# A change to a kernel

A Trainium2 kernel in Tile for eight cores. Each change is traced through the code before it is run; then its result is given, and at the end why.

## The inputs

From the reference program:

~~~python
kernel_name = 'mk_perceiver_d1_seqx_r2_4ba89f'
~~~

The reference program's inputs, by name, type and shape, before any split over the cores:

~~~text
x: bfloat16 [2, 512, 512]
ctx_1024: bfloat16 [2, 8192, 512]
L0_attn_Wq: bfloat16 [512, 512]
L0_attn_Wkv: bfloat16 [512, 128]
L0_attn_Wo: bfloat16 [512, 512]
L0_attn_norm_w: bfloat16 [512]
L0_attn_norm_b: bfloat16 [512]
L0_attn_out_norm_w: bfloat16 [512]
L0_attn_out_norm_b: bfloat16 [512]
L0_ffn_router_w: bfloat16 [8, 512]
L0_ffn_w_gate: bfloat16 [8, 1024, 512]
L0_ffn_w_up: bfloat16 [8, 1024, 512]
L0_ffn_w_down: bfloat16 [8, 512, 1024]
~~~

## The kernel

This version passes the check below.

~~~python
import random
from contextlib import ExitStack
import concourse.bass as bass
from concourse import mybir
F32 = mybir.dt.float32
F16 = mybir.dt.float16
BF16 = mybir.dt.bfloat16
U32 = mybir.dt.uint32
ACT = mybir.ActivationFunctionType
ALU = mybir.AluOpType
AX = mybir.AxisListType
GROUPS = [list(range(8))]
EPS = 1e-5
NF = 8
TRIALS = 300
TICK = 3.41333
WAIT = {"PE": 0, "DVE": 0, "ACT": 0, "POOL": 0, "SP": 0.0}
class View:
    def __init__(self, tile, region=None, n=0, chain=()):
        self.tile, self.region, self.n, self.chain = tile, region, n, chain
    def __getitem__(self, idx):
        if self.region is not None:
            return View(self.tile, self.region, self.n, self.chain + (("__getitem__", (idx,), {}),))
        idx = idx if isinstance(idx, tuple) else (idx,)
        region, n = [], 1
        for d, size in enumerate(self.tile.shape):
            i = idx[d] if d < len(idx) else slice(None)
            r = range(size)[i] if isinstance(i, slice) else range(i, i + 1)
            region.append((r[0], r[-1] + 1))
            if d:
                n *= len(r)
        return View(self.tile, region, n, (("__getitem__", (idx,), {}),))
    def __getattr__(self, name):
        if name.startswith("__"):
            raise AttributeError(name)
        def call(*a, **k):
            n = self.n
            if name == "broadcast_to":
                n = 1
                for v in a[0][1:]:
                    n *= v
            return View(self.tile, self.region, n, self.chain + ((name, a, k),))
        return call
    def real(self):
        v = self.tile.get()
        for name, a, k in self.chain:
            v = getattr(v, name)(*a, **k)
        return v
class LazyTile:
    def __init__(self, pool, shape, dtype, name, bufs, tag):
        self.pool, self.shape, self.dtype, self.name, self.bufs, self.tag = pool, list(shape), dtype, name, bufs, tag
        self.handle, self.log, self.ops = None, [], []
    def get(self):
        if self.handle is None:
            kw = {} if self.bufs is None else {"bufs": self.bufs}
            self.handle = self.pool.pool.tile(self.shape, self.dtype, name=self.name, **kw)
        return self.handle
class LazyPool:
    def __init__(self, prog, pool, bufs, psum=False):
        self.prog, self.pool, self.bufs, self.psum, self.tags = prog, pool, bufs, psum, {}
    def tile(self, shape, dtype, name, bufs=None):
        t = LazyTile(self, shape, dtype, name, bufs, self.tags.setdefault(name, []))
        lane = self.prog.lane if name in ("r", "m") or self.prog.lane == 9 else 0
        t.line = self.tags.setdefault((name, lane), [])
        t.line.append(t)
        t.limit = bufs or self.bufs
        t.tag.append(t)
        return View(t)
class Op:
    def __init__(self, eng, fn, dur, group, after=0.0):
        self.eng, self.fn, self.dur, self.group, self.after = eng, fn, dur, group, after
        self.preds, self.tiles, self.alts = {}, [], [(eng, fn, dur, None)]
def is16(v):
    return v.tile.dtype in (BF16, F16) and not v.tile.pool.psum
class Prog:
    def __init__(self):
        self.ops, self.group, self.lane = [], 0, 0
    def add(self, eng, fn, dur, reads, writes, after=0.0):
        op = Op(eng, fn, dur, self.group, after)
        i = len(self.ops)
        for v, w in [(v, False) for v in reads] + [(v, True) for v in writes]:
            t = v.tile
            region = None if t.pool.psum else v.region
            for region2, w2, j in t.log:
                if (w or w2) and j != i and (region is None or all(a < d and c < b for (a, b), (c, d) in zip(region, region2))):
                    op.preds[j] = max(op.preds.get(j, 0.0), 1.0 if w and not w2 and self.ops[j].after else 0.0)
            t.log.append((region, w, i))
            if not t.ops or t.ops[-1] != i:
                t.ops.append(i)
            if t not in op.tiles:
                op.tiles.append(t)
        self.ops.append(op)
        return op
    def order(self, bump):
        ops = self.ops
        succ = [[] for _ in ops]
        for i, op in enumerate(ops):
            for j in op.preds:
                succ[j].append(i)
        path = [0.0] * len(ops)
        for op in ops:
            op.dur = min(alt[2] for alt in op.alts)
        for i in range(len(ops) - 1, -1, -1):
            path[i] = ops[i].dur + ops[i].after + max([path[k] + 0.15 for k in succ[i]], default=0.0)
        key = [(op.group, -path[i] - bump[i], i) for i, op in enumerate(ops)]
        count, chosen, columns = {}, [None] * len(ops), {}
        left = [len(op.preds) for op in ops]
        ready_at = [0.0] * len(ops)
        pend = {e: set() for e in ("PE", "DVE", "ACT", "POOL", "SP")}
        for i, op in enumerate(ops):
            if not left[i]:
                for alt in op.alts:
                    pend[alt[0]].add(i)
        free = dict.fromkeys(pend, 9.0)
        free["SP"] = 9.8
        done, start, table = 0, [None] * len(ops), None
        opened, live, seen, fin = {}, {}, {}, {}
        sp_next = [i for i, op in enumerate(ops) if op.eng == "SP"][::-1]
        while done < len(ops):
            best = None
            for e, cand in pend.items():
                picks = []
                for i in cand:
                    op = ops[i]
                    if e == "SP" and i != sp_next[-1]:
                        continue
                    t0 = max(ready_at[i], free[e])
                    ok = True
                    for t in op.tiles:
                        if t.handle is None and id(t) not in opened:
                            tag = id(t.tag)
                            if t.line[seen.get(id(t.line), 0)] is not t or len(live.setdefault(tag, set())) >= t.limit:
                                ok = False
                                break
                            t0 = max(t0, fin.get(tag, 0.0))
                    if not ok:
                        continue
                    if e == "ACT" and op.alts[0][3] not in (None, table):
                        t0 += 1.28
                    if len(op.alts) > 1:
                        ends = {n: max(t0 if n == e else ready_at[i], free[n]) + d for n, _, d, _ in op.alts}
                        if min(ends, key=ends.get) != e:
                            continue
                    picks.append((t0, key[i], i, e))
                if not picks:
                    continue
                pick = min(picks)
                end = pick[0] + next(alt[2] for alt in ops[pick[2]].alts if alt[0] == e)
                soon = [p for p in picks if p[1] < pick[1] and p[0] - pick[0] < WAIT[e] * (end - p[0])]
                if soon:
                    pick = min(soon, key=lambda p: p[1])
                if best is None or pick[0] < best[0]:
                    best = pick
            if best is None:
                return float("inf"), start, chosen
            t0, _, i, e = best
            op = ops[i]
            alt = next(alt for alt in op.alts if alt[0] == e)
            op.eng, op.fn, op.dur, op_table = chosen[i] = alt
            for t in op.tiles:
                if id(t) not in opened:
                    tag = id(t.tag)
                    opened[id(t)] = True
                    seen[id(t.line)] = seen.get(id(t.line), 0) + 1
                    live.setdefault(tag, set()).add(id(t))
            dur = op.dur
            if e == "ACT":
                table = op_table or table
            elif e == "PE":
                tick = int(t0 / TICK)
                streak = 0
                while columns.get(tick - 1 - streak, 0) >= 3060 and streak < 2:
                    streak += 1
                dur = max(0.025, op_table * (0.000835, 0.000417, 0.000514)[streak])
                end_tick = int((t0 + dur) / TICK)
                columns[end_tick] = columns.get(end_tick, 0) + op_table
            start[i] = t0
            free[op.eng] = t0 + dur
            end = t0 + dur
            for alt in op.alts:
                pend[alt[0]].discard(i)
            if op.eng == "SP":
                sp_next.pop()
            for k in succ[i]:
                o = ops[k]
                lat = op.after or (0.0 if op.eng == o.eng == "PE" else 0.13 if op.eng == o.eng else 0.2)
                if o.preds[i]:
                    lat = o.preds[i]
                ready_at[k] = max(ready_at[k], end + lat)
                left[k] -= 1
                if not left[k]:
                    for alt in o.alts:
                        pend[alt[0]].add(k)
            for t in op.tiles:
                count[id(t)] = count.get(id(t), len(t.ops)) - 1
                if count[id(t)] == 0:
                    tag = id(t.tag)
                    live[tag].discard(id(t))
                    fin[tag] = max(fin.get(tag, 0.0), end + 0.18)
            done += 1
        length = max(start[i] + alt[2] + ops[i].after for i, alt in enumerate(chosen))
        return length, start, chosen
    def search(self):
        rnd = random.Random(1)
        n = len(self.ops)
        best_bump = [0.0] * n
        best = self.order(best_bump)
        for trial in range(TRIALS):
            bump = list(best_bump)
            if trial % 2:
                a = rnd.randrange(n)
                v = rnd.uniform(-30, 30)
                for i in range(a, min(n, a + rnd.randrange(1, 40))):
                    bump[i] += v
            else:
                for _ in range(rnd.randrange(1, 30)):
                    bump[rnd.randrange(n)] += rnd.uniform(-20, 20)
            new = self.order(bump)
            if new[0] <= best[0]:
                best, best_bump = new, bump
        return best
    def issue(self):
        _, start, chosen = self.search()
        for i in sorted(range(len(start)), key=lambda i: (start[i], i)):
            chosen[i][1]()
def views(x):
    return [v for v in x if isinstance(v, View)]
def real(x):
    return x.real() if isinstance(x, View) else x
class Engine:
    def __init__(self, prog, name, eng):
        self.prog, self.name, self.eng = prog, name, eng
    def plan(self, m, *a, **k):
        outs = views([a[0]] if a else []) + views([k[x] for x in ("out", "accum_out") if x in k])
        ins_ = views(a[1:]) + views([v for n, v in k.items() if n not in ("out", "accum_out")])
        n, table = outs[0].n, None
        if self.name == "PE":
            dur, table = max(0.025, n * 0.00051), n
        elif self.name == "DVE":
            if m in ("tensor_reduce", "bn_stats", "max", "max_index"):
                n = max(v.n for v in ins_)
            fast = all(is16(v) for v in outs + [v for v in ins_ if v.n > 1])
            if m in ("tensor_copy", "tensor_scalar"):
                rate = 0.25 if fast else 0.5 if all(v.tile.dtype in (BF16, F16) for v in outs + ins_) else 1.0
            elif m == "tensor_tensor":
                rate = 0.5 if fast else 1.0
            else:
                rate = 1.0
            dur = 0.07 + n * 0.00104 * rate + (0.06 if m == "scalar_tensor_tensor" else 0.0)
            if m == "tensor_scalar" and ins_[0].tile.pool.psum:
                dur += 0.07
        elif self.name == "ACT":
            dur = 0.045 + n * 0.0009 + (0.09 if "accum_out" in k else 0.0)
            if m == "activation":
                f = k["func"]
                if not isinstance(k.get("scale", 1.0), float) and n < 128:
                    dur = 0.29
                table = "gelu" if f == ACT.Gelu_apprx_tanh else "exp" if f in (ACT.Exp, ACT.Tanh) else None
        elif k.get("op") == ALU.pow:
            dur = 0.35 + 0.16 * n
        else:
            dur = 0.03 + n * (0.0009 if m == "memset" else 0.0021)
        eng = self.eng
        def fn():
            getattr(eng, m)(*[real(x) for x in a], **{n_: real(v) for n_, v in k.items()})
        return (self.name, fn, dur, table), ins_, outs
    def __getattr__(self, m):
        if m.startswith("__"):
            raise AttributeError(m)
        return lambda *a, **k: either(self.prog, self.plan(m, *a, **k))
def either(prog, *plans):
    op = prog.add(*plans[0][0][:1], None, 0.0, *plans[0][1:])
    op.alts = [p[0] for p in plans]
    op.dur = min(p[0][2] for p in plans)
    return op
def input_shard_spec():
    al = ("core_a", "core_b", "hbm")
    return {
        "ctx_1024": (None, al, None),
        "L0_ffn_w_gate": (None, al, None),
        "L0_ffn_w_up": (None, al, None),
        "L0_ffn_w_down": (None, None, al),
    }
def kernel(tc, ins, outs):
    nc = tc.nc
    x, ctx = ins["x"], ins["ctx_1024"]
    out = outs[0]
    prog = Prog()
    pe, dve, act, pool = (Engine(prog, n, e) for n, e in
                          (("PE", nc.tensor), ("DVE", nc.vector), ("ACT", nc.scalar), ("POOL", nc.gpsimd)))
    with (
        tc.sbuf_pool(name="cst", bufs=1) as cst_,
        tc.sbuf_pool(name="wk", bufs=2) as wk_,
        tc.sbuf_pool(name="sm", bufs=2) as sm_,
        tc.psum_pool(name="ps", bufs=1) as ps_,
    ):
        cst, wk, sm = LazyPool(prog, cst_, 1), LazyPool(prog, wk_, 2), LazyPool(prog, sm_, 2)
        ps = LazyPool(prog, ps_, 1, psum=True)
        def copy(out, in_):
            either(prog, act.plan("copy", out=out, in_=in_), dve.plan("tensor_copy", out=out, in_=in_))
        def sbuf_tt(**k):
            either(prog, dve.plan("tensor_tensor", **k), pool.plan("tensor_tensor", **k))
        def load(out, in_, us, transpose=False, late=1.3):
            f = nc.sync.dma_start_transpose if transpose else nc.sync.dma_start
            return prog.add("SP", lambda: f(out=real(out), in_=real(in_)), us, [], [out], after=late)
        crossed = []
        def send(dst, src, sem, us, **how):
            def fn():
                c = cc[0]
                inc = c.remote_dma_broadcast_einops(dst.real(), src.real(), remote_sem=S[sem], **how)
                c.wait_inc(S[sem], inc, acquire=[dst.real()])
            op = prog.add("POOL", fn, 0.06, [src], [dst], after=us + (2.0 if sem < 4 else 1.3))
            op.preds[opened[0]] = 0.0
            return op
        def send_all(parts, sem, us):
            def fn():
                c = cc[0]
                inc = sum(c.remote_dma_broadcast_einops(d.real(), v.real(), remote_sem=S[sem], **how) for d, v, how in parts)
                c.wait_inc(S[sem], inc, acquire=[d.real() for d, _, _ in parts])
            op = prog.add("POOL", fn, 0.1, [v for _, v, _ in parts], [d for d, _, _ in parts], after=us + 1.1)
            op.preds[opened[0]] = 0.0
        def G():
            return ps.tile([128, 512], F32, name="g", bufs=3)
        def PO():
            return ps.tile([128, 512], F32, name="po", bufs=2)
        def RT(shape=(128, 512), dt=F32):
            return ps.tile(list(shape), dt, name="r", bufs=2)
        def MT(shape=(128, 512), dt=F32):
            return ps.tile(list(shape), dt, name="m", bufs=1)
        xn = [cst.tile([128, 4, 512], BF16, name=f"xn{b}") for b in range(2)]
        cn = [[cst.tile([128, 4, 512], BF16, name=f"cn{b}{c}") for c in range(2)] for b in range(2)]
        ctxT = [[cst.tile([128, 4, 512], BF16, name=f"ctxT{c}" if b == 0 else f"ctxT1{c}") for c in range(2)] for b in range(2)]
        for k in range(4):
            load(xn[0][:, k, :], x[0, k * 128:(k + 1) * 128, :], 0.39)
        xs = cst.tile([128, 512], BF16, name="xs")
        transposes = []
        pid = []
        def load_own(b):
            def fn():
                if not pid:
                    pid.append(nc.sync.partition_id())
                nc.sync.dma_start(out=xs[0:64].real(), in_=x[b, bass.ds(pid[0] * 64, 64), :])
            prog.add("SP", fn, 0.4, [], [xs[0:64]], after=1.5)
        def load_ctxT(b, c):
            transposes.append(load(ctxT[b][c][:], ctx[b, c * 512:(c + 1) * 512, :], 1.87, True))
        def load_cn(b, c):
            load(cn[b][c][:], ctx[b, c * 512:(c + 1) * 512, :].rearrange("(k p) d -> p k d", p=128), 1.57)
        for c in range(2):
            load_ctxT(0, c)
            load_cn(0, c)
        load(xn[1][:], x[1].rearrange("(k p) d -> p k d", p=128), 1.57)
        xT = [cst.tile([128, 4, 512], BF16, name="xT", bufs=2) for b in range(2)]
        transposes.append(load(xT[1][:], x[1], 1.87, True))
        load_ctxT(1, 0)
        load_ctxT(1, 1)
        wgT = cst.tile([128, 4, 1024], BF16, name="wgT")
        wuT = cst.tile([128, 4, 1024], BF16, name="wuT")
        for t, n, c in ((wgT, "gate", 0), (wgT, "gate", 1), (wuT, "up", 0)):
            w_ = ins["L0_ffn_w_" + n][c * 4:(c + 1) * 4].rearrange("e f d -> (e f) d")
            transposes.append(load(t[:, :, c * 512:(c + 1) * 512], w_, 1.87, True))
        warm = cst.tile([128, 512], BF16, name="warm")
        dve.memset(warm[:], 0.0)
        idb = cst.tile([128, 128], BF16, name="idb")
        idf = cst.tile([128, 128], F32, name="idf")
        for t in (idb, idf):
            pool.memset(t[:], 1.0)
            pool.affine_select(out=t[:], in_=t[:], compare_op=ALU.is_equal, fill=0.0, base=0,
                               pattern=[[-1, 128]], channel_multiplier=1)
        mhalf = cst.tile([128, 4], F32, name="mhalf")
        pool.memset(mhalf[:], -0.5)
        idh = cst.tile([128, 128], F16, name="idh")
        pool.tensor_copy(out=idh[:], in_=idf[:])
        onesh = cst.tile([128, 128], F16, name="onesh")
        nw = cst.tile([128, 4], F32, name="nw")
        nb = cst.tile([128, 4], F32, name="nb")
        rwT = cst.tile([128, 4, 8], BF16, name="rwT")
        csr = cst.tile([128, 8], F32, name="csr")
        def warmup(n):
            t = G()
            for i in range(n):
                pe.matmul(t[:], warm[:, 0:128], warm[:], start=True, stop=True)
        def stats(src, eps1, mul, n):
            st = sm.tile([64, 6], F32, name="st" + n)
            dve.bn_stats(out=st[:], in_=src)
            mv = sm.tile([64, 2], F32, name="mv" + n)
            dve.bn_aggr(out=mv[:], in_=st[:])
            r = sm.tile([64, 1], F32, name="r" + n)
            dve.tensor_scalar(out=r[:], in0=mv[:, 1:2], scalar1=mul, scalar2=eps1, op0=ALU.mult, op1=ALU.add)
            pool.tensor_tensor(out=r[:], in0=r[:], in1=mhalf[0:64, 0:1], op=ALU.pow)
            return mv, r
        recv = [cst.tile([128, 4, 2, 512], BF16, name=f"recv{b}") for b in range(2)]
        kva = [cst.tile([68, 4, 8, 16], F16, name=f"kva{b}") for b in range(2)]
        vv = [cst.tile([128, 4, 64], F16, name=f"vv{b}") for b in range(2)]
        hsa = [cst.tile([128, 2, 8, 2, 64], BF16, name=f"hsa{b}") for b in range(2)]
        wba = [[recv[b][:, 2 * i:2 * i + 2].rearrange("p a h f -> p (a h f)").bitcast(F16)
                .rearrange("p (r e t) -> p r e t", r=8, e=4) for i in range(2)] for b in range(2)]
        CUT = [(0, 2), (2, 3), (3, 4)]
        yr = [[cst.tile([128, j1 - j0, 8, 64], BF16, name=f"yr{b}{i}") for i, (j0, j1) in enumerate(CUT)] for b in range(2)]
        def fsrc(b, i):
            p, a0, a1 = ((0, 0, 2), (64, 0, 1), (64, 1, 2))[i]
            return recv[b][p:p + 64, a0:a1].rearrange("p a h f -> p (a h f)").rearrange("p (r f) -> p r f", r=8)
        fa = [[fsrc(b, i) for i in range(3)] for b in range(2)]
        nmd = cst.tile([128, 4, 128], F16, name="nmd")
        ones_col = cst.tile([128, 1], F16, name="ones_col")
        shared = [t[:] for t in recv + vv + hsa + yr[0] + yr[1]] + [t[0:64] for t in kva]
        rbm = [cst.tile([128, 2, 512], F32, name=f"rbm{b}") for b in range(2)]
        def prep_x(b, k):
            tp = ps.tile([128, 4, 128], BF16, name="r" if k % 2 or b else "po", bufs=2)
            for j in range(4):
                pe.transpose(tp[:, j, :], xn[b][:, k, j * 128:(j + 1) * 128], idb[:])
            copy(out=xT[b][:, :, k * 128:(k + 1) * 128], in_=tp[:])
        class Rows:
            def __init__(self, b):
                self.b = b
                self.mv = cst.tile([128, 4, 2], F32, name=f"mv4{b}")
                self.rf = cst.tile([128, 2, 4], F32, name=f"rf{b}")
                self.hl = cst.tile([128, 2, 2, 4], F16, name=f"hl{b}")
            def stats(self, k):
                st = sm.tile([128, 6], F32, name=f"sta{k}", bufs=1)
                dve.bn_stats(out=st[:], in_=xn[self.b][:, k, :])
                dve.bn_aggr(out=self.mv[:, k, :], in_=st[:])
            def rstd(self, a, b):
                r = self.rf[:, 0, a:b]
                dve.tensor_scalar(out=r, in0=self.mv[:, a:b, 1], scalar1=EPS, scalar2=None, op0=ALU.add)
                pool.tensor_tensor(out=r, in0=r, in1=mhalf[:, a:b], op=ALU.pow)
            def split(self):
                dve.tensor_tensor(out=self.rf[:, 1, :], in0=self.mv[:, :, 0], in1=self.rf[:, 0, :], op=ALU.mult)
                dve.tensor_copy(out=self.hl[:, 0], in_=self.rf[:])
                dve.tensor_tensor(out=self.hl[:, 1], in0=self.rf[:], in1=self.hl[:, 0], op=ALU.subtract)
            def bc(self, s):
                pb = ps.tile([128, 512], F32, name="r", bufs=2)
                for k in range(4):
                    for i in range(2):
                        pe.matmul(pb[:, k * 128:(k + 1) * 128], self.hl[:, i, s, k:k + 1].broadcast_to((128, 128)), idh[:],
                                  start=(i == 0), stop=(i == 1))
                copy(out=rbm[self.b][:, s, :], in_=pb[:])
        cs = [cst.tile([128, NF], F32, name=f"cs{b}") for b in range(2)]
        def colsum(b, f):
            act.activation(out=warm[:], in_=cn[b][f // 4][:, f % 4, :], func=ACT.Copy, scale=-1.0, accum_out=cs[b][:, f:f + 1])
        def prep1():
            r1 = Rows(1)
            for k in range(4):
                r1.stats(k)
            r1.rstd(0, 4)
            yield 6
            r1.split()
            yield 1
            r1.bc(0)
            r1.bc(1)
            yield 1
            tp = RT((128, 2, 4), BF16)
            for i, nme in enumerate(("norm_w", "norm_b")):
                pe.transpose(tp[:, i, :], rows[nme][:], idb[:4, :4])
            dve.tensor_copy(out=nw[:], in_=tp[:, 0, :])
            dve.tensor_copy(out=nb[:], in_=tp[:, 1, :])
            yield 1
            tp = RT((128, 4, 8), BF16)
            for k in range(4):
                pe.transpose(tp[:, k, :], rw[:, k * 128:(k + 1) * 128], idb[:8, :8])
            dve.tensor_copy(out=rwT[:], in_=tp[:])
            yield 2
            pc = RT((128, 8))
            for k in range(4):
                pe.matmul(pc[:], onesh[:], rwT[:, k, :], start=(k == 0), stop=(k == 3))
            dve.tensor_copy(out=csr[:], in_=pc[:])
            yield 0
        def weight_transposes():
            n_ = 0
            for n in ("up", "down"):
                for e in range(4 if n == "up" else 0, 8):
                    tp = ps.tile([128, 4, 128], BF16, name="g", bufs=3)
                    src = wnat[n, e // 4]
                    for j in range(4):
                        pe.transpose(tp[:, j, :], src[:, e % 4, j * 128:(j + 1) * 128], idb[:])
                    if n == "down":
                        o = wdT[e // 4][:, e % 4, :].rearrange("p (f j) -> p j f", j=4)
                    else:
                        o = wuT[:, :, e * 128:(e + 1) * 128]
                    copy(out=o, in_=tp[:])
                    n_ += 1
                    if n_ % 2 == 0:
                        yield
        pgs, gelus = {}, []
        POOL_F = ()
        GROUP1 = {0: 0, 1: 3}
        def gemms(b, s0):
            hT = cst.tile([128, NF, 512], F16, name="hT", bufs=2)
            po = {}
            xs = {}
            def gemm2(k, f):
                if f == 0:
                    po[k] = PO() if b == 1 or k < 2 else MT() if k == 2 else RT()
                pe.matmul(po[k][:], hT[:, f].rearrange("p (m k) -> p k m", k=4)[:, k], cn[b][f // 4][:, f % 4, :],
                          start=(f == 0), stop=(f == NF - 1))
            def send_part(k):
                pt = wk.tile([128, 2, 512], BF16, name=f"pt{k}", bufs=1)
                copy(out=pt[:, 0], in_=po[k][:])
                dve.tensor_tensor(out=pt[:, 1], in0=po[k][:], in1=pt[:, 0], op=ALU.subtract)
                send(recv[b][:, k], pt[:], s0 + k, 0.73, rearrange="R (S p) h f -> S (R p) h f")
            def scale(f, pg):
                u = wk.tile([128, 512], F32, name="u", bufs=4)
                dve.tensor_tensor(out=u[:], in0=pg[:], in1=rbm[b][:, 0, :], op=ALU.mult)
                xs[f] = u
            def act_mul(f):
                xx = wk.tile([128, 512], F16, name="xx", bufs=4)
                g = wk.tile([128, 512], F16, name="g", bufs=4)
                kw = dict(out=xx[:], in0=rbm[b][:, 1, :], scalar=cs[b][:, f:f + 1], in1=xs.pop(f)[:], op0=ALU.mult, op1=ALU.add)
                if b == 1 and f in POOL_F:
                    mc = wk.tile([128, 512], F32, name="th", bufs=2)
                    act.activation(out=mc[:], in_=rbm[b][:, 1, :], func=ACT.Identity, scale=cs[b][:, f:f + 1])
                    pool.tensor_tensor(out=xx[:], in0=kw["in1"], in1=mc[:], op=ALU.add)
                else:
                    dve.scalar_tensor_tensor(**kw)
                act.activation(out=g[:], in_=xx[:], func=ACT.Gelu_apprx_tanh)
                gelus.append(len(prog.ops) - 1)
                sbuf_tt(out=hT[:, f, :], in0=g[:], in1=xx[:], op=ALU.mult)
            def gemm1(b, f):
                pg = {3: MT, 4: RT}.get(f, G)() if b == 0 else G()
                for k in range(4):
                    pe.matmul(pg[:], ctxT[b][f // 4][:, k, (f % 4) * 128:(f % 4 + 1) * 128], xT[b][:, k, :],
                              start=(k == 0), stop=(k == 3))
                    if k == 1:
                        yield
                pgs[b, f] = pg
            LAG = 4
            NK = 4 if b == 0 else 2
            for f in range(NF):
                prog.group = GROUP1[b]
                if (b, f) not in pgs:
                    yield from gemm1(b, f)
                pg = pgs[b, f]
                colsum(b, f)
                scale(f, pg)
                act_mul(f)
                yield
                prog.group = (0, 3)[b]
                if f >= LAG:
                    for k in range(NK):
                        gemm2(k, f - LAG)
                        if k % 2:
                            yield
            prog.group = (0, 3)[b]
            if b == 0:
                rest = [(k, f) for f in (4, 5) for k in range(4)] + [(k, f) for k in range(4) for f in (6, 7)]
            else:
                rest = [(k, f) for f in range(NF - LAG, NF) for k in range(2)] + [(k, f) for k in range(2, 4) for f in range(NF)]
            for i, (k, f) in enumerate(rest):
                gemm2(k, f)
                if f == NF - 1:
                    send_part(k)
                if i % 2 == 1:
                    yield
        def wide(t, k):
            return t[:, k:k + 2].rearrange("p a t -> p (a t)")
        x2 = [cst.tile([64, 512], F32, name=f"x2{b}") for b in range(2)]
        z0 = cst.tile([128, 512], F16, name="z0")
        hs = cst.tile([128, 512], BF16, name="hs")
        dw = cst.tile([128, 8, 64], F16, name="dw")
        qTas = [cst.tile([68, 8, 64], F16, name=f"qTa{b}") for b in range(2)]
        zT = cst.tile([128, 5, 64], F16, name="zT")
        on = cst.tile([128, 5, 64], F16, name="on")
        oT = cst.tile([128, 5, 64], F16, name="oT")
        x2T = cst.tile([128, 9, 64], BF16, name="x2T")
        x2hl = cst.tile([128, 2, 512], BF16, name="x2hl")
        def clear(after):
            n = len(prog.ops)
            pool.memset(nmd[:], 0.0)
            pool.memset(ones_col[:], 1.0)
            pool.memset(onesh[:], 1.0)
            for b in range(2):
                pool.memset(kva[b][64:68], 1.0)
            for t in (xs, z0, zT, *qTas, on, oT, x2hl, x2T, hs, dw):
                part = t[:, t.tile.shape[1] - 1, :] if t.tile in (zT.tile, on.tile, oT.tile, x2T.tile) else t[64:t.tile.shape[0]]
                pool.memset(part, 0.0)
            pool.iota(iota8[:], pattern=[[1, 8]], base=0, channel_multiplier=0, allow_small_or_imprecise_dtypes=True)
            for op in prog.ops[n:]:
                op.preds[after] = 0.0
        def attention(b, s0):
            x1p = MT() if b == 0 else PO()
            for k in range(4):
                for h in range(2):
                    pe.matmul(x1p[:], sel[:, k:k + 2].rearrange("p k i a -> p (k i a)"), recv[b][:, k, h, :],
                              start=(k == 0 and h == 0), stop=False)
                if k >= 1 and k < 3:
                    yield 2
            pe.matmul(x1p[:], idb[:], xs[:], start=False, stop=True)
            mv, r = stats(x1p[0:64], EPS * EPS, 1.0 + EPS, f"b{b}")
            dve.tensor_scalar(out=z0[0:64], in0=x1p[0:64], scalar1=mv[:, 0:1], scalar2=r[:], op0=ALU.subtract, op1=ALU.mult)
            x1 = wk.tile([64, 512], F32, name="x1", bufs=1)
            copy(out=x1[:], in_=x1p[0:64])
            yield 5
            tz = RT((128, 4, 64))
            for k in range(4):
                pe.matmul(tz[:, k, :], z0[:, k * 128:(k + 1) * 128], idh[:, 0:64], start=True, stop=True)
            for k in range(4):
                either(prog, dve.plan("tensor_scalar", out=zT[:, k, :], in0=tz[:, k, :], scalar1=nw[:, k:k + 1],
                                      scalar2=nb[:, k:k + 1], op0=ALU.mult, op1=ALU.add),
                       act.plan("activation", out=zT[:, k, :], in_=tz[:, k, :], func=ACT.Identity, scale=nw[:, k:k + 1],
                                bias=nb[:, k:k + 1]))
            yield 3
            pk = MT((128, 2, 64))
            for k in range(4):
                pe.matmul(pk[:, 0, :], wkv[:, k, :], zT[:, k, :], start=(k == 0), stop=(k == 3))
            for k in range(4):
                pe.matmul(pk[:, 1, :], wide(zT, k), wkv[:, k, 64:128], start=(k == 0), stop=(k == 3))
            kk = wk.tile([64, 64], F16, name="kk", bufs=1)
            copy(out=kk[:], in_=pk[0:64, 0, :])
            vk = wk.tile([64, 64], F16, name="vk", bufs=1)
            copy(out=vk[:], in_=pk[0:64, 1, :])
            send_all([(kva[b][0:64], kk[:].rearrange("p (j t) -> p j t", j=4), dict(repeat="R p j t -> S p j R t")),
                      (vv[b][:], vk[:].rearrange_multi_partition("(j p) f -> j p f", j=4), dict(repeat="R j p f -> S (R p) j f"))],
                     s0, 0.36)
            qTa = qTas[b]
            pq = RT((128, 4, 64))
            for c in range(4):
                for k in range(4):
                    pe.matmul(pq[:, c, :], wq[:, k, c * 128:(c + 1) * 128], zT[:, k, :], start=(k == 0), stop=(k == 3))
            dve.tensor_scalar(out=qTa[0:64, 0::2, :], in0=pq[0:64], scalar1=0.125, scalar2=None, op0=ALU.mult)
            act.activation(out=qTa[0:64, 1::2, :], in_=pq[64:128], func=ACT.Copy, scale=0.125)
            xb = wk.tile([64, 512], F32, name="xb", bufs=1)
            sbuf_tt(out=xb[:], in0=x1[:], in1=onb[:], op=ALU.add)
            yield 5
            for hp in range(4):
                if hp == 2:
                    yield 2
                s = RT()
                pe.matmul(s[:], qTa[:, 2 * hp:2 * hp + 2, :].rearrange("p a t -> p (a t)"),
                          kva[b][:].rearrange("p j r t -> p (j r t)"), start=True, stop=True)
                dve.tensor_reduce(out=nmd[:, hp, 64 + hp:65 + hp], in_=s[:], axis=AX.X, op=ALU.max, negate=True)
            yield 3
            nmT = MT((128, 4, 128))
            for hp in range(4):
                pe.matmul(nmT[:, hp, :], nmd[:, hp, :], idh[:], start=True, stop=True)
            copy(out=qTa[64:68].rearrange("p (c a) t -> p c (a t)", c=4), in_=nmT[64:68])
            yield 2
            pav = MT((128, 4, 65))
            pj = []
            def scores(j):
                st = RT()
                pe.matmul(st[:], kva[b][:, j].rearrange("p r t -> p (r t)"),
                          qTa[:].rearrange("p h t -> p (h t)"), start=True, stop=True)
                p = wk.tile([128, 512], F16, name="p", bufs=4)
                act.activation(out=p[:], in_=st[:], func=ACT.Exp)
                pj.append(p)
            def av(j):
                for hp in range(4):
                    pe.matmul(pav[:, hp, 0:64], pj[j][:, hp * 128:(hp + 1) * 128], vv[b][:, j, :],
                              start=(j == 0 and hp == 0), stop=False, skip_group_check=True)
                    pe.matmul(pav[:, hp, 64:65], pj[j][:, hp * 128:(hp + 1) * 128], ones_col[:],
                              start=False, stop=(j == 3 and hp == 3), skip_group_check=True)
            scores(0)
            scores(1)
            yield 2
            scores(2)
            scores(3)
            av(0)
            yield 2
            av(1)
            av(2)
            yield 1
            av(3)
            rl = sm.tile([128, 4], F32, name="rl")
            dve.reciprocal(out=rl[:], in_=pav[:, :, 64])
            dve.tensor_tensor(out=on[:, 0:4], in0=pav[:, :, 0:64], in1=rl[:].unsqueeze(2).broadcast_to((128, 4, 64)), op=ALU.mult)
            yield 2
            to = RT((128, 4, 128))
            for hp in range(4):
                pe.matmul(to[:, hp, :], wide(on, hp), idh[:], start=True, stop=True)
            copy(out=oT[0:64, 0:4], in_=to[0:64, :, 0:64])
            copy(out=oT[64:128, 0:4], in_=to[0:64, :, 64:128])
            yield 2
            po = RT()
            for c in range(4):
                pe.matmul(po[:], wide(oT, c), wo[:, c, :], start=(c == 0), stop=(c == 3))
            mv, r = stats(po[0:64], EPS, 1.0, f"c{b}")
            t = wk.tile([64, 512], F32, name="t", bufs=1)
            dve.scalar_tensor_tensor(out=t[:], in0=po[0:64], scalar=mv[:, 0:1], in1=onw[:], op0=ALU.subtract, op1=ALU.mult)
            dve.scalar_tensor_tensor(out=x2[b][0:64], in0=t[:], scalar=r[:], in1=xb[:], op0=ALU.mult, op1=ALU.add)
            yield 4
        def router(b, s0, s1):
            copy(out=x2hl[0:64, 0], in_=x2[b][:])
            sbuf_tt(out=x2hl[0:64, 1], in0=x2[b][:], in1=x2hl[0:64, 0], op=ALU.subtract)
            th = MT((128, 8, 64))
            for h in range(2):
                for k in range(4):
                    pe.matmul(th[:, h * 4 + k, :], x2hl[:, h, k * 128:(k + 1) * 128], idb[:, 0:64], start=True, stop=True)
            mv, r = stats(x2[b][0:64], EPS, 1.0, f"d{b}")
            dve.tensor_scalar(out=hs[0:64], in0=x2[b][0:64], scalar1=mv[:, 0:1], scalar2=r[:], op0=ALU.subtract, op1=ALU.mult)
            copy(out=x2T[:, 0:8], in_=th[:])
            yield 3
            tb = RT((128, 4, 64))
            for k in range(4):
                pe.matmul(tb[:, k, :], hs[:, k * 128:(k + 1) * 128], idb[:, 0:64], start=True, stop=True)
            for i in range(2):
                hsb = wk.tile([128, 2, 64], BF16, name=f"hsb{i}", bufs=1)
                copy(out=hsb[:], in_=tb[:, 2 * i:2 * i + 2])
                send(hsa[b][:, i], hsb[:], s0 if i == 0 else s1, 0.73, repeat="R p k t -> S p R k t")
            pl = MT((128, 8))
            for k in range(8):
                pe.matmul(pl[:], wide(x2T, k), rwT[:, k % 4, :], start=(k == 0), stop=(k == 7))
            lg = sm.tile([64, 8], F32, name="lg")
            dve.scalar_tensor_tensor(out=lg[:], in0=csr[0:64], scalar=mv[:, 0:1], in1=pl[0:64], op0=ALU.mult, op1=ALU.subtract)
            dve.tensor_scalar(out=lg[:], in0=lg[:], scalar1=r[:], scalar2=-1.0, op0=ALU.mult, op1=ALU.mult)
            top = sm.tile([64, 8], F32, name="top")
            dve.max(out=top[:], in_=lg[:])
            ix = sm.tile([64, 8], U32, name="ix")
            dve.max_index(out=ix[:], in_max=top[:], in_values=lg[:])
            ixf = sm.tile([64, 2], F32, name="ixf")
            dve.tensor_copy(out=ixf[:], in_=ix[:, 0:2])
            S28 = (64, 2, 8)
            lg2 = lg[:].unsqueeze(1).broadcast_to(S28)
            tm2 = top[:, 0:2].unsqueeze(2).broadcast_to(S28)
            oh = sm.tile([64, 2, 8], F32, name="oh")
            dve.tensor_tensor(out=oh[:], in0=iota8[0:64].unsqueeze(1).broadcast_to(S28),
                              in1=ixf[:].unsqueeze(2).broadcast_to(S28), op=ALU.is_equal)
            d = sm.tile([64, 2, 8], F32, name="d")
            dve.tensor_tensor(out=d[:], in0=lg2, in1=tm2, op=ALU.subtract)
            e = sm.tile([64, 2, 8], F32, name="e")
            dve.tensor_scalar(out=e[:], in0=d[:], scalar1=0.0, scalar2=None, op0=ALU.min)
            act.activation(out=e[:], in_=e[:], func=ACT.Exp)
            fa_ = sm.tile([64, 2, 8], F32, name="fa_")
            dve.scalar_tensor_tensor(out=fa_[:], in0=lg2, scalar=-1.0, in1=tm2, op0=ALU.mult, op1=ALU.max)
            kp = sm.tile([64, 2, 8], F32, name="kp")
            dve.scalar_tensor_tensor(out=kp[:], in0=fa_[:], scalar=-0.02, in1=d[:], op0=ALU.mult, op1=ALU.is_le)
            dve.scalar_tensor_tensor(out=kp[:, 1], in0=oh[:, 0], scalar=1.0, in1=kp[:, 1], op0=ALU.is_lt, op1=ALU.mult)
            dve.tensor_tensor(out=e[:], in0=e[:], in1=kp[:], op=ALU.mult)
            sg = sm.tile([64, 2], F32, name="sg")
            dve.tensor_reduce(out=sg[:], in_=e[:], axis=AX.X, op=ALU.add)
            dve.tensor_scalar(out=sg[:], in0=sg[:], scalar1=2.0, scalar2=None, op0=ALU.mult)
            dve.reciprocal(out=sg[:], in_=sg[:])
            W = sm.tile([64, 8], F32, name="W")
            dve.tensor_scalar(out=W[:], in0=oh[:, 0], scalar1=sg[:, 0:1], scalar2=None, op0=ALU.mult)
            dve.scalar_tensor_tensor(out=W[:], in0=oh[:, 1], scalar=sg[:, 1:2], in1=W[:], op0=ALU.mult, op1=ALU.add)
            dve.tensor_tensor(out=dw[0:64], in0=idh[0:64, 0:64].unsqueeze(1).broadcast_to((64, 8, 64)),
                              in1=W[:].unsqueeze(2).broadcast_to((64, 8, 64)), op=ALU.mult)
            yield 5
            pw = RT()
            pe.matmul(pw[:], onesh[:], dw[:].rearrange("p e t -> p (e t)"), start=True, stop=True)
            for i in range(2):
                wb = wk.tile([128, 4, 64], F16, name=f"wb{i}", bufs=1)
                copy(out=wb[:].rearrange("p e t -> p (e t)"), in_=pw[:, i * 256:(i + 1) * 256])
                send(wba[b][i], wb[:], s0 + 1 + i, 1.46, repeat="R p e t -> S p R e t")
            yield 0
        def moe(b, s0):
            ha = cst.tile([128, 8, 512], BF16, name="hT", bufs=2)
            for e in range(8):
                pg, pu = G(), PO()
                for w_, p_ in ((wgT, pg), (wuT, pu)):
                    for k in range(4):
                        pe.matmul(p_[:].rearrange("p (r t) -> p r t", r=8), w_[:, k, e * 128:(e + 1) * 128],
                                  hsa[b][:, k // 2, :, k % 2, :], start=(k == 0), stop=(k == 3))
                        if k % 2:
                            yield
                th = wk.tile([128, 512], F32, name="th", bufs=2)
                act.activation(out=th[:], in_=pg[:], func=ACT.Tanh, scale=0.5)
                a = wk.tile([128, 512], F32, name="u", bufs=4)
                dve.scalar_tensor_tensor(out=a[:], in0=th[:], scalar=1.0, in1=pg[:], op0=ALU.add, op1=ALU.mult)
                m = wk.tile([128, 512], F32, name="m", bufs=2)
                dve.tensor_tensor(out=m[:], in0=a[:], in1=pu[:], op=ALU.mult)
                sbuf_tt(out=ha[:, e, :].rearrange("p (r t) -> p r t", r=8), in0=m[:].rearrange("p (r t) -> p r t", r=8),
                                   in1=wba[b][e // 4][:, :, e % 4, :], op=ALU.mult)
            for i, (j0, j1) in enumerate(CUT):
                prog.group += 0.1
                n = j1 - j0
                ys = wk.tile([128, 8, n, 64], BF16, name=f"ys{i}", bufs=1)
                py = [PO() if jj == 0 else G() for jj in range(n)]
                order = [(jj, e) for jj in range(n) for e in range(8)]
                for n_, (jj, e) in enumerate(order):
                    j = j0 + jj
                    pe.matmul(py[jj][:], wdT[e // 4][:, e % 4, j * 128:(j + 1) * 128], ha[:, e, :], start=(e == 0), stop=(e == 7))
                    if e == 7:
                        v = py[jj][:].rearrange("p (r t) -> p r t", r=8)
                        if n == 1:
                            act.copy(out=ys[:, 0:4, jj, :], in_=v[:, 0:4])
                            dve.tensor_copy(out=ys[:, 4:8, jj, :], in_=v[:, 4:8])
                        else:
                            copy(out=ys[:, :, jj, :], in_=v)
                send(yr[b][i][:], ys[:], s0 + i, 0.37 * n, rearrange="R p S j t -> S p j R t")
        ov = out.rearrange("b (r t) d -> b t r d", r=8)
        def home(b, s0):
            for i, (j0, j1) in enumerate(CUT):
                n = j1 - j0
                pz = RT((128, n * 128))
                for jj in range(n):
                    for R in range(0, 8, 2):
                        pe.matmul(pz[:, jj * 128:(jj + 1) * 128], yr[b][i][:, jj, R:R + 2, :].rearrange("p r t -> p (r t)"), idb[:], start=(R == 0), stop=(R == 6),
                                  skip_group_check=True)
                c_ = slice(j0 * 128, j1 * 128)
                prog.group += 0.01
                fo = wk.tile([64, n * 128], BF16, name=f"fo{i}", bufs=1)
                dve.tensor_tensor(out=x2[b][:, c_], in0=pz[0:64], in1=x2[b][:, c_], op=ALU.add)
                dve.tensor_tensor(out=fo[:], in0=pz[64:128], in1=x2[b][:, c_], op=ALU.add)
                send(fa[b][i], fo[:], s0 + i, 0.37 * n, repeat="R p f -> S p R f")
                prog.add("SP", lambda s_=fa[b][i], d_=ov[b][:, :, c_]: nc.sync.dma_start(out=d_, in_=s_.real()), 0.4, [fa[b][i]], [])
        cc, S = [None], []
        def open_collective():
            cc[0] = es.enter_context(tc.collective(replica_groups=GROUPS, shared_outs=[v.real() for v in shared], sems=30))
            S.extend(cc[0].sems)
        load_cn(1, 0)
        load_cn(1, 1)
        rows = {}
        for i, n in enumerate(["norm_w", "norm_b"]):
            t = cst.tile([4, 128], BF16, name=n + "r")
            load(t[:], ins["L0_attn_" + n].rearrange("(k p) -> k p", p=128), 0.2)
            rows[n] = t
        rw = cst.tile([8, 512], BF16, name="rw")
        load(rw[:], ins["L0_ffn_router_w"][:, :], 0.2)
        wkv = cst.tile([128, 4, 128], BF16, name="wkv")
        load(wkv[:], ins["L0_attn_Wkv"].rearrange("(k p) d -> p k d", p=128), 0.73)
        wq = cst.tile([128, 4, 512], BF16, name="wq")
        load(wq[:], ins["L0_attn_Wq"].rearrange("(k p) d -> p k d", p=128), 1.57)
        onw = cst.tile([64, 512], BF16, name="onw")
        load(onw[:], ins["L0_attn_out_norm_w"].rearrange("(o d) -> o d", o=1).broadcast_to((64, 512)), 0.2)
        onb = cst.tile([64, 512], BF16, name="onb")
        load(onb[:], ins["L0_attn_out_norm_b"].rearrange("(o d) -> o d", o=1).broadcast_to((64, 512)), 0.2)
        wo = cst.tile([128, 4, 512], BF16, name="wo")
        load(wo[:], ins["L0_attn_Wo"].rearrange("(k p) d -> p k d", p=128), 1.57)
        sel = cst.tile([128, 5, 16, 4], BF16, name="sel")
        pool.memset(sel[:], 0.0)
        selm = cst.tile([128, 16], F32, name="selm")
        iota8 = cst.tile([128, 8], F32, name="iota8")
        def run(gen):
            for _ in gen:
                pass
        prog.group = 0
        warmup(5)
        dummy = cst.tile([128, 1], F32, name="dummy")
        act.activation(out=dummy[:], in_=idf[:, 0:1], func=ACT.Gelu_apprx_tanh)
        dve.tensor_reduce(out=selm[:], in_=idf[:].rearrange("p (r i) -> p i r", r=8), axis=AX.X, op=ALU.add)
        for k in range(4):
            pool.tensor_copy(out=sel[:, k, :, k], in_=selm[:])
        r0 = Rows(0)
        for k in range(4):
            prep_x(0, k)
            r0.stats(k)
        r0.rstd(0, 4)
        pow0 = len(prog.ops) - 1
        r0.split()
        r0.bc(0)
        r0.bc(1)
        clear(pow0)
        load_own(0)
        opened = [len(prog.ops)]
        op = prog.add("POOL", open_collective, 0.3, [], [], after=4.5)
        for i, o in enumerate(prog.ops):
            if o in transposes:
                op.preds[i] = 0.0
        run(gemms(0, 0))
        prog.group = 1
        run(prep1())
        prog.group = 2
        run(attention(0, 4))
        load_own(1)
        wnat = {}
        for n, tags in (("up", ("", "cn01")), ("down", ("xn0", "rbm0"))):
            for c in range(1 if n == "up" else 0, 2):
                t = cst.tile([128, 4, 512], BF16, name=tags[c])
                for e in range(4):
                    w_ = ins["L0_ffn_w_" + n][c * 4 + e]
                    if n == "down":
                        load(t[:, e, :].rearrange("p (j f) -> p j f", j=4), w_.rearrange("(p j) f -> p j f", p=128), 0.39)
                    else:
                        load(t[:, e, :], w_, 0.39)
                wnat[n, c] = t
        prog.group = 3
        run(gemms(1, 5))
        g1_end = max(i for i, op in enumerate(prog.ops) if op.eng == "PE")
        prog.group = 2
        op = act.activation(out=dummy[:], in_=idf[:, 0:1], func=ACT.Exp)
        for i in gelus:
            op.preds[i] = 0.0
        run(router(0, 9, 28))
        prog.group = 5
        wdT = [cst.tile([128, 4, 512], BF16, name="xT", bufs=2) for i in range(2)]
        run(weight_transposes())
        prog.group = 4
        prog.lane = 1
        run(attention(1, 12))
        run(router(1, 25, 29))
        prog.group, prog.lane = 20, 9
        for i in range(28):
            t = G()
            pe.matmul(t[:, 0:256], warm[:, 0:128], warm[:, 0:256], start=True, stop=True)
            prog.ops[-1].preds[g1_end] = 0.0
        prog.group = 6
        prog.lane = 0
        run(moe(0, 13))
        prog.group = 7
        home(0, 16)
        prog.group = 8
        run(moe(1, 19))
        prog.group = 10
        home(1, 22)
        with tc.manual_schedule(), ExitStack() as es:
            prog.issue()
~~~

## The check

Each version is built for the chip and then run in the instruction-level simulator with its race detector on. The run must end, and the outputs must be finite and agree with the reference within bounds. A version can fail by a data race, a semaphore race, a deadlock, NaN or inf, wrong values, a read of memory that it has not written, or a refusal by the build. The simulator fills memory that was never written with NaN and refuses most reads of bytes that still belong to an earlier tile. Tile gives a tile its slot at its first write; tiles of one tag take their slots in the order in which the code first writes them, while other ready work may be reordered; a deadlock over slots is found when the kernel is built. The race detector takes semaphore waits and drains, with what follows from them, as order. Queue order serves between TensorE's matmuls and transposes, except in the row-tile case below; on another engine it does not order a compute instruction's write after an earlier compute instruction's read, whatever the distance. It also counts as data races, when nothing orders them, two engines on one PSUM bank and 32-partition quadrant, reads included; two matmuls from different row tiles of one tiling mode into one bank and quadrant; and two Pool instructions in which different Q7 cores both read or both write the same 16 partitions, the cores being counted from each operand's start partition. A wait on an engine's compute instruction covers its earlier compute instructions. Most reads of SBUF or PSUM bytes last written under another tensor's name are refused, padding included.

## Change 1, to the kernel above

~~~diff
--- before.py
+++ after.py
@@ -12,7 +12,7 @@
 GROUPS = [list(range(8))]
 EPS = 1e-5
 NF = 8
-TRIALS = 300
+TRIALS = 500
 TICK = 3.41333
 WAIT = {"PE": 0, "DVE": 0, "ACT": 0, "POOL": 0, "SP": 0.0}
 class View:
@@ -91,7 +91,7 @@
                 op.tiles.append(t)
         self.ops.append(op)
         return op
-    def order(self, bump):
+    def order(self, bump, limit=float("inf")):
         ops = self.ops
         succ = [[] for _ in ops]
         for i, op in enumerate(ops):
@@ -151,7 +151,7 @@
                     pick = min(soon, key=lambda p: p[1])
                 if best is None or pick[0] < best[0]:
                     best = pick
-            if best is None:
+            if best is None or best[0] + path[best[2]] > limit:
                 return float("inf"), start, chosen
             t0, _, i, e = best
             op = ops[i]
@@ -215,7 +215,7 @@
             else:
                 for _ in range(rnd.randrange(1, 30)):
                     bump[rnd.randrange(n)] += rnd.uniform(-20, 20)
-            new = self.order(bump)
+            new = self.order(bump, best[0])
             if new[0] <= best[0]:
                 best, best_bump = new, bump
         return best
@@ -309,7 +309,7 @@
                 c = cc[0]
                 inc = c.remote_dma_broadcast_einops(dst.real(), src.real(), remote_sem=S[sem], **how)
                 c.wait_inc(S[sem], inc, acquire=[dst.real()])
-            op = prog.add("POOL", fn, 0.06, [src], [dst], after=us + (2.0 if sem < 4 else 1.3))
+            op = prog.add("POOL", fn, 0.06, [src], [dst], after=us + (2.2 if sem < 4 else 1.3))
             op.preds[opened[0]] = 0.0
             return op
         def send_all(parts, sem, us):
@@ -355,7 +355,7 @@
         load_ctxT(1, 1)
         wgT = cst.tile([128, 4, 1024], BF16, name="wgT")
         wuT = cst.tile([128, 4, 1024], BF16, name="wuT")
-        for t, n, c in ((wgT, "gate", 0), (wgT, "gate", 1), (wuT, "up", 0)):
+        for t, n, c in ((wgT, "gate", 0),):
             w_ = ins["L0_ffn_w_" + n][c * 4:(c + 1) * 4].rearrange("e f d -> (e f) d")
             transposes.append(load(t[:, :, c * 512:(c + 1) * 512], w_, 1.87, True))
         warm = cst.tile([128, 512], BF16, name="warm")
@@ -466,8 +466,8 @@
             yield 0
         def weight_transposes():
             n_ = 0
-            for n in ("up", "down"):
-                for e in range(4 if n == "up" else 0, 8):
+            for n in ("gate", "up", "down"):
+                for e in range(4 if n == "gate" else 0, 8):
                     tp = ps.tile([128, 4, 128], BF16, name="g", bufs=3)
                     src = wnat[n, e // 4]
                     for j in range(4):
@@ -475,7 +475,7 @@
                     if n == "down":
                         o = wdT[e // 4][:, e % 4, :].rearrange("p (f j) -> p j f", j=4)
                     else:
-                        o = wuT[:, :, e * 128:(e + 1) * 128]
+                        o = (wgT if n == "gate" else wuT)[:, :, e * 128:(e + 1) * 128]
                     copy(out=o, in_=tp[:])
                     n_ += 1
                     if n_ % 2 == 0:
@@ -814,7 +814,6 @@
         onb = cst.tile([64, 512], BF16, name="onb")
         load(onb[:], ins["L0_attn_out_norm_b"].rearrange("(o d) -> o d", o=1).broadcast_to((64, 512)), 0.2)
         wo = cst.tile([128, 4, 512], BF16, name="wo")
-        load(wo[:], ins["L0_attn_Wo"].rearrange("(k p) d -> p k d", p=128), 1.57)
         sel = cst.tile([128, 5, 16, 4], BF16, name="sel")
         pool.memset(sel[:], 0.0)
         selm = cst.tile([128, 16], F32, name="selm")
@@ -851,9 +850,10 @@
         prog.group = 2
         run(attention(0, 4))
         load_own(1)
+        load(wo[:], ins["L0_attn_Wo"].rearrange("(k p) d -> p k d", p=128), 1.57)
         wnat = {}
-        for n, tags in (("up", ("", "cn01")), ("down", ("xn0", "rbm0"))):
-            for c in range(1 if n == "up" else 0, 2):
+        for n, tags in (("gate", ("", "ctxT1")), ("up", ("cn00", "cn01")), ("down", ("xn0", "rbm0"))):
+            for c in range(1 if n == "gate" else 0, 2):
                 t = cst.tile([128, 4, 512], BF16, name=tags[c])
                 for e in range(4):
                     w_ = ins["L0_ffn_w_" + n][c * 4 + e]
~~~

### Trace

1. Hunks in order.
   - `TRIALS` goes from 300 to 500.
   - `order` gains `limit`, with an early return when `best[0] + path[best[2]] > limit`. `search` passes `best[0]`.
   - `send` models 2.2 instead of 2.0 for `sem < 4`.
   - The DMA-transpose loop keeps only (`wgT`, gate, 0).
   - `weight_transposes` covers gate 4..7, up 0..7 and down 0..7, and picks `wgT` or `wuT` as destination. It uses PSUM tag "g".
   - The load of `wo` is removed before `sel` and re-added after `run(attention(0, 4))` and `load_own(1)`.
   - `wnat` loads now cover gate c=1 (tag "ctxT1"), up c=0,1 (tags "cn00", "cn01") and down (tags "xn0", "rbm0").

2. Search pruning. Could an early return hand a partial schedule to `issue`? The early return gives length `inf`. `search` adopts a result only if `new[0] <= best[0]`. The first call, `best = self.order(best_bump)`, has no limit. If it yields a finite length, no `inf` result is ever adopted. `path` adds 0.15 per edge even between PE operations, where `lat` is 0.0, so it can over-prune. That only discards trials. `TRIALS` and the 2.2 constant alter only the chosen order and which engine an `either` operation takes, and every order still satisfies `preds`. Closed by `if new[0] <= best[0]`.

3. Transposes and the collective. `transposes` now holds ctxT (0,0), (0,1), xT[1], ctxT (1,0), (1,1) and the one gate block. The loop `if o in transposes: op.preds[i] = 0.0` makes `open_collective` wait for each of them, and every send has `op.preds[opened[0]]`. No later `load` passes `transpose=True`. The Trainium skill's page on DMA says a crossbar transpose must be kept apart from remote writes, and that separation still stands. The operations removed were otherwise waited for by `moe`'s matmuls, which read those columns.

4. Weight coverage. Who writes each column of `wgT` and `wuT`?
   - `wgT[:, :, 0:512]` comes from the DMA transpose.
   - `wgT` columns 512..1023 come from gate e=4..7: e=4 writes 512:640 and e=7 writes 896:1024.
   - `wuT` takes e=0 at 0:128 through e=7 at 896:1024, so all 1024 columns are written.
   - The sources `wnat[n, e // 4]` are ("gate",1), ("up",0), ("up",1), ("down",0) and ("down",1).
   - The loader uses `range(1 if n == "gate" else 0, 2)`, which produces exactly these five.

   Coverage is complete, and `run(weight_transposes())` is traced before `moe`, so its reads follow as recorded dependencies.

5. Reused tags. "ctxT1" is the name given for b=0, c=1 (`f"ctxT{c}" if b == 0`), with shape [128,4,512] BF16, the same as the new tile. Its readers are `gemm1(0, f)` for f=4..7, all traced in `gemms(0, 0)`. "cn00" is `cn[0][0]`, read by `colsum` and `gemm2` of batch 0. "cn01" was already reused. The batch 1 tiles have the names `ctxT11`, `cn10` and `cn11`, so they do not collide. The order model waits for the earlier tile through `live` and `t.limit`, and the earlier tile's readers need none of the new loads. These slots open without a cycle.

6. PSUM tag "g". Each `tp` is [128,4,128] BF16, which is 1024 bytes per partition and fits one bank. Each tile is filled by four transposes of even length and evacuated by one `copy`. There are now 20 such tiles instead of 12, taken through the same three slots. Nothing here needs another bank.

7. The moved load of `wo`. Does its write still come before its first read? The tile is declared early: `wo = cst.tile([128, 4, 512], BF16, name="wo")`. Its readers are in `attention`: `pe.matmul(po[:], wide(oT, c), wo[:, c, :], start=(c == 0), stop=(c == 3))`. `attention` runs for b=0 and for b=1.

   The tracing order is now:
   - `prog.group = 2`
   - `run(attention(0, 4))`
   - `load_own(1)`
   - `load(wo[:], ...)`

   `run` is `for _ in gen: pass`, so the generator is exhausted before the next line. All four batch 0 matmuls are therefore added before the load.

8. What `Prog.add` makes of that order. For c=0 of batch 0, `wo.tile.log` is empty, so the loop over `t.log` adds no pred for `wo` and appends `(region, False, i)`. The matmuls for c=1, 2 and 3 read other regions, and reads do not conflict with reads. Then `load` is added as `prog.add("SP", ..., [], [out], after=late)` with `w = True`. It meets four logged reads with overlapping regions, so `op.preds[j]` is set for each. The recorded relation is write after read: the load must come after the four batch 0 matmuls.

9. Could the search still place the load first? An operation becomes pending only when `left[k]` reaches 0, and `left` counts `op.preds`. The load has the four matmuls among its preds, so every schedule issues it after them. Changing `bump` or group keys alters priority only. `issue` then emits in order of `start`, and each matmul's start precedes the load's.

10. Is there another writer of `wo`? The `clear` list holds `xs, z0, zT, *qTas, on, oT, x2hl, x2T, hs, dw`, with `nmd`, `ones_col`, `onesh`, part of `kva` and `iota8` beside it; `wo` is absent. `shared` does not contain it either. The only other mention is the removed line. The batch 0 output projection therefore reads 4 × 512 BF16 values per partition that nothing has written under that name.

11. Is this a hang in the traced order? The matmuls need `oT`, not the load. The load and the weight loads behind it in `sp_next` wait on attention(0), which needs none of them. The model finds an order. In it, `get()` first calls `pool.tile` for `wo` from the matmul, a read with no earlier write. How the builder treats a slot whose first access is a read is not in the printed lines. If the build lets it through, the read meets bytes filled with NaN, which would flow through `po` into `x2[0]`.

12. Weighing. Steps 2 to 6 leave the pruning, weight coverage, tag reuse and collective order sound. Batch 1 would read a loaded `wo`. The batch 0 read of `wo` before its only write is certain on every schedule, and it is met first. NaN is its consequence, and a refusal or slot deadlock in the build is the lesser alternative. The forecast is a failure by a read of memory never written.

Verdict before the run: it reads memory that it has not written, or goes out of bounds (chance of passing: 2 in 100).

### Result

The version read memory that it had not written, or went out of bounds.

~~~text
concourse.bass_interp.WorkerFailure: Worker process crashed during simulation: 1 (exit code 1), 3 (exit code 1), 4 (exit code 1), 6 (exit code 1), 7 (exit code 1), 8 (exit code 1)
Worker 1 raised RuntimeError: Attempt to read data for sbuf tensor wo_834 (id: 155) accessed memory that's uninitialized
(The other workers' errors are in this exception's `raised`, and on stderr.)
~~~

## Trying a fix

Steps 7 to 10 found this fault: the `sbuf tensor wo_834` of the message is `wo`, read by batch 0's four output-projection matmuls. Its only `load` is traced after `run(attention(0, 4))`, so it is recorded as following those reads. Tracing it just before them restores the dependency.

~~~diff
--- before.py
+++ after.py
@@ -849,7 +849,7 @@
         run(prep1())
         prog.group = 2
+        load(wo[:], ins["L0_attn_Wo"].rearrange("(k p) d -> p k d", p=128), 1.57)
         run(attention(0, 4))
         load_own(1)
-        load(wo[:], ins["L0_attn_Wo"].rearrange("(k p) d -> p k d", p=128), 1.57)
         wnat = {}
         for n, tags in (("gate", ("", "ctxT1")), ("up", ("cn00", "cn01")), ("down", ("xn0", "rbm0"))):
~~~

All eight matmuls on `wo` now follow its one write. The load has no predecessor and sits between `load_own(0)` and `load_own(1)` in the SP order, so it adds no cycle, tile or byte, and still comes later than before the change. The search may choose another order, and the reused tags and the 20 transposed weight tiles have not yet run to the end; a fault there is possible but the trace finds none. Chance of passing: 86 in 100.

The patched version passed the check.

The pass confirms that the load now comes before the eight matmuls, and that the reused tags and 20 weight tiles end clean in the chosen order; the patched version was not run on a chip. No hunk was tested alone. The patch cures the fault: it adds the matmuls' wait for the load that they need, and puts `load_own(1)` behind the load in the SP order. It gives up the load's place behind batch 0's matmuls and `load_own(1)`. Directly after the `wo` tile is made would also serve.

## Why change 1 failed

The rule is the code's own, from `Prog.add`: where two operations conflict on a tile, the one added later depends on the one added earlier, so a load added after its reader is held behind it. Before the change, the load's place directly after the tile was made protected the batch 0 matmuls.

A chip would be harmed too: by the code, batch 0 would multiply by whatever SBUF held there, and wrong values would flow through `po` into `x2[0]` (not run).

The trace in hindsight. The decision fell in steps 7 to 10, which hold. Step 11 left open how the builder treats a slot first accessed by a read. The first result settles it here: the build went through and the simulator refused the read, so neither a build refusal nor a slot deadlock came first. Step 11's last sentence, that NaN would flow from the read through `po` into `x2[0]`, did not come about in the check, nor did step 12's "NaN is its consequence": the run stopped at the read itself. The failing version's build went through, which agrees with steps 2, 5 and 6 on pruning, slots and banks; its run stopped before `moe` used the transposed weights of step 4. The patched version keeps those hunks and passed, which agrees with steps 2 to 6 for the order that the search chose.

To carry over. When a load is moved in a kernel whose dependencies are recorded in call order, find the first call that reads the tile, in the earliest batch, and check that the load is still added before it.
